# A change to a kernel

A Trainium2 kernel in raw Bass. Each change is traced through the code before it is run; then its result is given, and at the end why.

## The inputs

The reference program's inputs, by name, type and shape:

~~~text
x: float32 [3125, 128]
src: int32 [100000]
dst: int32 [100000]
edge_weight: float32 [100000]
L0_gnn_W1: float32 [3, 128, 128]
L0_gnn_b1: float32 [3, 128]
L0_gnn_W2: float32 [3, 128, 128]
L0_gnn_b2: float32 [3, 128]
L0_gnn_gamma: float32 [3, 128]
L0_gnn_beta: float32 [3, 128]
L1_gnn_W_in: float32 [128, 32]
L1_gnn_b_in: float32 [32]
L1_gnn_Wl0: float32 [32, 128]
L1_gnn_bl0: float32 [128]
L1_gnn_Wr0: float32 [32, 128]
L1_gnn_br0: float32 [128]
L1_gnn_att0: float32 [4, 32]
L1_gnn_bo0: float32 [128]
L1_gnn_g0: float32 [128]
L1_gnn_be0: float32 [128]
L1_gnn_Wl1: float32 [128, 128]
L1_gnn_bl1: float32 [128]
L1_gnn_Wr1: float32 [128, 128]
L1_gnn_br1: float32 [128]
L1_gnn_att1: float32 [4, 32]
L1_gnn_bo1: float32 [128]
L1_gnn_g1: float32 [128]
L1_gnn_be1: float32 [128]
L1_gnn_Wl2: float32 [128, 128]
L1_gnn_bl2: float32 [128]
L1_gnn_Wr2: float32 [128, 128]
L1_gnn_br2: float32 [128]
L1_gnn_att2: float32 [4, 32]
L1_gnn_bo2: float32 [128]
L1_gnn_g2: float32 [128]
L1_gnn_be2: float32 [128]
L1_gnn_W_out: float32 [128, 128]
L1_gnn_b_out: float32 [128]
L2_gnn_hyperedge_weight: float32 [625]
L2_gnn_W: float32 [128, 128]
L2_gnn_b: float32 [128]
L3_gnn_mW1: float32 [257, 128]
L3_gnn_mb1: float32 [128]
L3_gnn_mW2: float32 [128, 128]
L3_gnn_mb2: float32 [128]
L3_gnn_uW1: float32 [256, 128]
L3_gnn_ub1: float32 [128]
L3_gnn_ln_g: float32 [128]
L3_gnn_ln_b: float32 [128]
L3_gnn_uW2: float32 [128, 128]
L3_gnn_ub2: float32 [128]
~~~

## The kernel

This version passes the check below. Parts that the changes do not touch are left out, as marked.

~~~python
from contextlib import ExitStack
from itertools import count
import concourse.bass as bass
from concourse import mybir
F32 = mybir.dt.float32
BF16 = mybir.dt.bfloat16
F16 = mybir.dt.float16
I32 = mybir.dt.int32
ALU = mybir.AluOpType
ACT = mybir.ActivationFunctionType
AX_X = mybir.AxisListType.X
N = 3125
E = 100000
D = 128
HYPER = 625
HEADS, HID = 4, 32
P = 125
WIN = N // P
TILES = E // P
RROWS = 100
TPR = TILES // RROWS
HALF = 4
QUADS = TILES // HALF
RING = 20
STAGES = RING // HALF
HELD = 18
TEAMS = QUADS + WIN - 1
BLOCKS = 14
BSTEPS = TEAMS // BLOCKS
BT = BSTEPS * HALF
SIDE_BLOCKS = BLOCKS // 2
GROUP = BSTEPS // 4
# ... lines 33 to 35 left out
STEPS = TEAMS * HALF
PAIR = 2 * HALF
LOOPS = TEAMS // 2
AHEAD = 4
PAD = STEPS + AHEAD * HALF
ACCW = D + 2 * HEADS + 1
ROW = D + HEADS
BIG = 1.0e30
ROUND = 12582912.0
EPS = 1e-5
PICK = 4
PER = 4
# ... lines 48 to 58 stand in the diff
assert RING % PICK == 0 and FIRST <= GROUP and IDLE in (0, 1) and E // RROWS == 2 * HALF * P and FIRST + PER * LAST == PICKS and LAST < BLOCKS - 1
GROUPS = (WIN + 3) // 4
CHUNK = 261
SIDE = 2 * CHUNK
FIELDS = 6
COLS = FIELDS * SIDE
UNIT = 16
FIVE = 5
assert QUADS % RING == 0 and RING % HALF == 0 and TILES % HALF == 0
assert TEAMS == BLOCKS * BSTEPS and BSTEPS % AHEAD == 0 and GROUP * AHEAD == BSTEPS and BT <= 128
assert TEAMS % AHEAD == 0 and COLS >= N and UNIT ** FIELDS <= 2 ** 24 and WIN % FIVE == 0
assert STEPS % PAIR == 0 and WIN * P == N and TILES * P == E
class Link:
    def __init__(self, eng, sem):
        self.eng, self.sem, self.n = eng, sem, 0
# ... lines 74 to 77 left out
def each(ap, n):
    return ap.unsqueeze(2).broadcast_to([ap.shape[0], ap.shape[1], n])
def rows_of(ap, n):
    return ap.unsqueeze(1).broadcast_to([ap.shape[0], n, ap.shape[1]])
# ... lines 82 to 85 left out
class Scope:
# ... lines 87 to 99 left out
    def sb(self, name, shape, dt=F32):
        return self.ctx.enter_context(self.nc.sbuf_tensor(f"{name}_{self.stage}", shape, dt))
    def ps(self, name, shape, dt=F32):
        return self.ctx.enter_context(self.nc.psum_tensor(f"{name}_{self.stage}", shape, dt))
    def sem(self, name):
        self.used.append(self.nc.alloc_semaphore(f"{name}_{self.stage}"))
        return self.used[-1]
    def sems(self, name):
        return [self.sem(f"{name}{p}") for p in range(2)]
    def block(self):
        return self.ctx.enter_context(self.nc.Block())
PIECES = ((0, 112), (112, P))
def wide(eng, dst, src, sem):
    for lo, hi in PIECES:
        eng.dma_start(dst[lo:hi], src[lo:hi]).then_inc(sem, 16)
def load(nc, pairs):
    with Scope(nc) as sc:
# ... lines 117 to 119 left out
        def _(sp):
            for dst, src in pairs:
                sp.dma_start(dst, src, allow_slow_non_contiguous=dst.shape[0] * dst.shape[-1] < 1000).then_inc(loaded, 16)
            sp.wait_ge(loaded, 16 * len(pairs))
# ... lines 124 to 205 left out
def normalize(nc, y, eps, before=None, gain=None, shift=None, func=None, after=None, store=None):
    with Scope(nc) as sc:
# ... lines 208 to 213 left out
        stored = sc.sem("stored")
        block = sc.block()
        if store is not None:
            @block.sync
            def _(sp):
# ... lines 219 to 221 left out
                sp.wait_ge(stored, 16 * len(PIECES) * (WIN // FIVE))
# ... lines 223 to 316 left out
        for sem in pair:
            eng.sem_inc(sem, 1)
def before(i, unit=1):
# ... lines 320 to 322 left out
def landed(i, dmas=1):
    return 16 * dmas * (i + 1)
# ... lines 325 to 328 left out
    for sem in freed:
# ... lines 330 to 339 left out
def windows_of(nc, eng, g, k, n=AHEAD):
    return nc.values_load_multi_w_load_instructions(g.team_win[0:1, bass.ds(k + 1, n)], engines=(eng.engine,), min_val=0, max_val=WIN - 1,
                                                    skip_runtime_bounds_check_because="prepare counts them up from 0, one for each later window")[1]
# ... lines 343 to 353 left out
    for sem, count in values_ready:
# ... lines 355 to 361 left out
def neighbour_sums(nc, g, table, y):
    width = D + 1
    with Scope(nc) as sc:
# ... lines 365 to 371 left out
        fetched, staged, rows_in, made, summed, added = (sc.sems(x) for x in ("fetched", "staged", "rows_in", "made", "summed", "added"))
# ... lines 373 to 407 left out
def begin(eng, *sems):
    for sem in sems:
        eng.sem_inc(sem, AHEAD)
def after(k, lag=0):
    return k - lag + 1 + AHEAD
def gather_quads(pool, table, rows, now, held_up, staged, kept, rows_in, picks=()):
# ... lines 414 to 422 left out
def pass_quads(sp, g, now, staged, rows_in, here, kept, step_done, held, picks, lead, fetch, fetched, fetching):
    def stage(n, group):
        sp.dma_start(now[:, n, :], g.tile_src[:, bass.ds(HALF * HALF * group, HALF * HALF)]).then_inc(staged[n], 16)
    def free(quad):
        last = sp.value_load(g.quad_done[0:1, bass.ds(quad, 1)], min_val=1 + AHEAD, max_val=TEAMS + AHEAD)
        sp.wait_ge(step_done, last)
        sp.sem_inc(kept, 1)
    def quads(i):
        for q in range(RING):
# ... lines 432 to 435 left out
            if q in picks:
                hold(sp, rows_in[q], landed(i, HALF - 1), fetching)
                sp.wait_ge(fetched[picks.index(q)], landed(i, len(PIECES)))
# ... lines 439 to 468 left out
    def __init__(self, eng, sem, base=0):
        self.eng, self.sem, self.base, self.n = eng, sem, base, 0
# ... lines 471 to 478 left out
def attention(nc, g, table, xl, xr, ft, att, own_att, own_logit):
    SOFT = 37
    with Scope(nc) as sc:
# ... lines 482 to 495 left out
        nodes = sc.sb("nodes", [P, WIN])
        srcs = sc.sb("srcs", [P, GROUP * P], F16)
        hot_n = ft[0:P, :].rearrange("p (w e) -> p w e", e=P)
# ... lines 499 to 519 left out
        late = sums[:, 1, 256:256 + ROW]
        wide_srcs = turn[0:P, 0, 0:GROUP * P]
        held_up_too = sc.sem("held_up_too")
        srcs_in, laid, noded, mixed, evicted, stored, fetching, returned = (sc.sem(x) for x in ("srcs_in", "laid", "noded", "mixed", "evicted", "stored", "fetching", "returned"))
# ... lines 524 to 526 left out
        held_up, warm, own_ready, step, soft, here, kept, spread, reduced, scaled, summed = (sc.sem(x) for x in names)
# ... lines 528 to 537 left out
        def _(sp):
# ... lines 539 to 543 left out
            sp.wait_ge(mixed, len(CUTS) * (PICKS + 1))
# ... lines 545 to 547 left out
        def _(act):
            begin(act, made, tailed)
            act.copy(warmed[:, :], g.eps[0:P, :]).then_inc(warm, 1)
# ... lines 551 to 556 left out
            def widen(c, m, i, q):
                act.wait_ge(hot_in[q], landed(m))
                act.wait_ge(closed, after(c, 2))
                act.copy(hot32[:, q % 2, :], hot[:, q, :]).then_inc(made, 1)
                act.copy(values[:, q % 2, :, D:ACCW], tail[:, bass.ds(HALF * AHEAD * i + HALF * q, HALF), :]).then_inc(tailed, 1)
            flat_srcs = g.picked_src.rearrange("t e -> (t e)")
            def load_srcs(t, n=PER):
                act.dma_start(srcs[:, 0:n * P], flat_srcs[bass.ds(t * P, n * P)].partition_broadcast(P)).then_inc(srcs_in, 16)
            def lay(m, n=PER):
                act.wait_ge(srcs_in, landed(m))
                act.copy(wide_srcs[:, 0:n * P], srcs[:, 0:n * P]).then_inc(laid, 1)
            def store_picked(t, bank=mixture):
                act.wait_ge(mixed, len(CUTS) * (t + 2))
                if not (isinstance(t, int) and t == 0):
                    act.wait_ge(stored, landed(t - 1, len(PIECES)))
                act.copy(picked, bank).then_inc(evicted, 1)
                act.wait_ge(evicted, t + 1)
                wide(act, store[bass.ds(t, 1), :, :].rearrange("a p f -> (a p) f"), picked, stored)
# ... lines 575 to 586 left out
            act.wait_ge(laid, 1)
# ... lines 588 to 591 left out
            act.wait_ge(laid, 2)
# ... lines 593 to 612 left out
            def lay_next(b):
                lay(b + 1)
                act.wait_ge(laid, b + 2)
# ... lines 616 to 633 left out
            last = TEAMS - BSTEPS
# ... lines 635 to 643 left out
            for q in range(2):
                act.wait_ge(hot_t_in[q], landed(TEAMS // AHEAD))
            act.wait_ge(stored, landed(PICKS - 1, len(PIECES)))
            act.wait_ge(srcs_in, landed(LAST + 1))
        @block.tensor
        def _(pe):
            begin(pe, spread, closed)
            pe.sem_inc(mixed, len(CUTS))
            def spread_rows(k, m, q, source):
                p = q % 2
                quad, at, w = source
                own = [parts[:, part, bass.ds(w, 1), :].rearrange("p w f -> p (w f)") for part in range(3)]
                pe.wait_ge(hot_t_in[q], landed(m))
                pe.wait_ge(summed, after(k, 2))
                for j in range(HALF):
                    for part in range(3):
                        pe.matmul(zp[:, p, j, 0:ROW], hot_t[:, q, j * P:(j + 1) * P], own[part], start=part == 0 and j % 2 == 0, stop=False, skip_group_check=True)
                hold(pe, here, (quad & 255) + 1, held_up_too)
                for half in range(2):
                    ins = pe.matmul(zp[:, p, 2 * half:2 * half + 2, 0:ROW], g.ident[0:P, 0:P], rows[:, bass.ds(at, 1), 2 * half:2 * half + 2, :].rearrange("p a j f -> p (a j) f"),
                                    start=False, stop=True, skip_group_check=True)
                ins.then_inc(spread, 1)
# ... lines 666 to 674 left out
            def pick(t, r, bank=mixture):
                pe.wait_ge(noded, len(CUTS) * t + r + 1)
                if r == 0 and not (isinstance(t, int) and t == 0):
                    pe.wait_ge(evicted, t)
                for w in range(*CUTS[r]):
                    ins = pe.matmul(bank, hot_n[:, w, :], xr[:, w, :], start=w == 0, stop=w == WIN - 1)
                ins.then_inc(mixed, 1)
# ... lines 682 to 758 left out
        def _(dve):
            begin(dve, scaled, reduced, summed, weighted, accd)
            def point(t, i, r):
                lo, hi = CUTS[r]
                dve.wait_ge(mixed, len(CUTS) * t + r + 1)
                src = wide_srcs.rearrange("p (t e) -> p t e", e=P)[:, bass.ds(i, 1), :].broadcast_to([P, hi - lo, P])
                dve.tensor_tensor(hot_n[:, lo:hi, :], src, each(nodes[:, lo:hi], P), ALU.is_equal).then_inc(noded, 1)
# ... lines 766 to 768 left out
            dve.wait_ge(laid, 1)
# ... lines 770 to 804 left out
            def weigh(c, i, q, at):
                dve.wait_ge(closed, after(c, 2))
                dve.tensor_tensor(values[:, q % 2, :, 0:D].rearrange("p j (h c) -> p j h c", h=HEADS),
                                  rows[:, bass.ds(at, 1), :, 0:D].rearrange("p a j (h c) -> p (a j) h c", h=HEADS),
                                  tail[:, bass.ds(HALF * AHEAD * i + HALF * q, HALF), 0:HEADS].unsqueeze(3).broadcast_to([P, HALF, HEADS, HID]), ALU.mult).then_inc(weighted, 1)
# ... lines 810 to 814 left out
            def softmax(b):
# ... lines 816 to 852 left out
                first = g.first[:, bass.ds(BT * b, BT)]
# ... lines 854 to 872 left out
            dve.wait_ge(laid, 2)
# ... lines 874 to 877 left out
            def both(b, i, picking):
                first = isinstance(i, int) and i == 0
                for q in range(AHEAD):
                    k = BSTEPS * b + AHEAD * i + q
                    c = k - BSTEPS
                    if picking:
                        choose(b, i, q)
                    for stage, _ in enumerate(logits(k, i, q)):
                        if stage == 0:
                            if q == 0:
                                pairs = step_pairs(nc, dve, g, c)
                            weigh(c, i, q, pairs[q][0])
                        elif q > 1 or not first:
                            add_team(c - 2, (q - 2) % AHEAD, pairs[q][1])
            def rest_of(b, picking):
                with dve.Fori(1, GROUP) as i:
                    both(b, i, picking)
                ws = windows_of(nc, dve, g, BSTEPS * b - 2, 2)
                for q in range(2):
                    add_team(BSTEPS * b - 2 + q, q + 2, ws[q])
                softmax(b)
            with dve.Fori(1, LAST) as b:
                if IDLE == 0:
                    dve.wait_ge(laid, b + 2)
                both(b, 0, IDLE == 0)
                if IDLE:
                    dve.wait_ge(laid, b + 2)
                rest_of(b, True)
            with dve.Fori(LAST, BLOCKS) as b:
                both(b, 0, False)
                rest_of(b, False)
            last = TEAMS - BSTEPS
            def close(i):
                pairs = step_pairs(nc, dve, g, last + AHEAD * i)
                for q in range(AHEAD):
                    c = last + AHEAD * i + q
                    weigh(c, i, q, pairs[q][0])
                    if q > 1 or not isinstance(i, int):
                        add_team(c - 2, (q - 2) % AHEAD, pairs[q][1])
            close(0)
            with dve.Fori(1, GROUP) as i:
                close(i)
            ws = windows_of(nc, dve, g, TEAMS - 2, 2)
            for q in range(2):
                add_team(TEAMS - 2 + q, q + 2, ws[q])
def message_sums(nc, g, table, at, pa, pb):
# ... lines 924 to 930 stand in the diff
        hot = sc.sb("hot", [P, AHEAD, HALF * P], BF16)
        hot_t = sc.sb("hot_t", [P + 3, AHEAD, HALF * P], BF16)
        onehot = sc.sb("onehot", [P, AHEAD, HALF, P])
        own_parts = sc.sb("own_parts", [P + 3, 3, WIN, D], BF16)
# ... lines 935 to 942 stand in the diff
        z, values, picked = (flat[:, e - n:e] for n, e in zip(places, ends_at))
        z = z.rearrange("p (a j f) -> p a j f", a=2, f=D)
        values = values.rearrange("p (a j f) -> p a j f", a=2, f=width)
        picked = picked.rearrange("p (a f) -> p a f", a=2)
# ... lines 947 to 958 stand in the diff
        hot_in, hot_t_in, ew_in = ([sc.sem(f"{x}{q}") for q in range(AHEAD)] for x in ("hot_in", "hot_t_in", "ew_in"))
        block = sc.block()
        batches = TEAMS // steps
        @block.gpsimd
        def _(pool):
            gather_quads(pool, table, rows, now, held_up, staged, kept, rows_in, OFTEN)
        @block.sync
        def _(sp):
            def fetch(i, q):
                n = OFTEN.index(q)
                sp.wait_ge(stored[n % 2], before(len(OFTEN) // 2 * i + n // 2 + 1, 16 * len(PIECES)))
                wide(sp, rows[:, q, HALF - 1, :], g.more_rows[bass.ds(len(OFTEN) * i + n, 1), :, :].rearrange("a p f -> (a p) f"), fetched[n])
            pass_quads(sp, g, now, staged, rows_in, here, kept, added, HALF, OFTEN, 1, fetch, fetched, fetching)
        @block.scalar
        def _(act):
            begin(act, made, active)
            prime(act, stored)
# ... lines 976 to 982 left out
            def widen(k, m, q):
                act.wait_ge(hot_in[q], landed(m))
                act.wait_ge(summed, after(k, AHEAD))
                for j in range(HALF):
                    ins = act.activation(onehot[:, q, j, :], hot[:, q, j * P:(j + 1) * P], ACT.Identity, scale=g.ew[:, bass.ds(HALF * k + j, 1)])
                ins.then_inc(made, 1)
            def apply(k, p):
                act.wait_ge(added, after(k))
# ... lines 991 to 1055 stand in the diff
            pe.sem_inc(mixed, 2)
            def spread_rows(k, m, q, w):
                p = q % 2
                pe.wait_ge(hot_t_in[q], landed(m))
                pe.wait_ge(ew_in[q], landed(m))
                pe.wait_ge(added, after(k, 2))
                for j in range(HALF):
                    for part in range(3):
                        ins = pe.matmul(zp[:, p, j, :], hot_t[:, q, j * P:(j + 1) * P], own_parts[:, part, bass.ds(w, 1), :].rearrange("p w f -> p (w f)"),
                                        start=part == 0 and j == 0, stop=part == 2, skip_group_check=True)
                ins.then_inc(spread, 1)
            def pick(t, p, r):
                lo, hi = halves[r]
                pe.wait_ge(noded, 2 * t + r + 1)
                if r == 0:
                    pe.wait_ge(evicted, t + 1)
                for w in range(lo, hi):
                    ins = pe.matmul(mixture[:, p, 0:3 * D], hot_n[:, w, :], row_parts[:, w, :, :].rearrange("p k f -> p (k f)"), start=w == 0, stop=w == WIN - 1)
                ins.then_inc(mixed, 1)
            def sum_team(k, q):
                pe.wait_ge(made, after(k))
                pe.wait_ge(active, after(k))
                pe.wait_ge(accd, after(k, 2))
# ... lines 1079 to 1093 stand in the diff
            for t in range(SET):
                for r in range(2):
# ... lines 1096 to 1107 stand in the diff
            begin(dve, added, accd)
            dve.sem_inc(evicted, 2)
            link = Link(dve, step)
            link(dve.tensor_scalar(nodes[:, :], g.iota[0:P, 0:WIN], float(P), g.lane[:, :], ALU.mult, ALU.add))
            link(dve.tensor_scalar(nodes[:, :], nodes[:, :], float(-(N // 2)), None, ALU.add))
            for w in range(0, WIN, FIVE):
                rest = pa[:, w:w + FIVE, :]
                for k in range(3):
                    link(dve.tensor_copy(row_parts[:, w:w + FIVE, k, :], rest))
                    if k < 2:
# ... lines 1118 to 1135 stand in the diff
                    link(dve.tensor_copy(own_parts[:, k, w:w + FIVE, :], rest))
                    if k < 2:
                        link(dve.tensor_tensor(left[:, :, :], rest, own_parts[:, k, w:w + FIVE, :], ALU.subtract))
                    rest = left[:, :, :]
# ... lines 1140 to 1151 stand in the diff
                row = g.acc[:, bass.ds(w, 1), 0:width]
                dve.tensor_tensor(row, row, sums[:, p:p + 1, 0:width], ALU.add).then_inc(accd, 1)
            def add_rows(k, p, quad, slot):
                dve.wait_ge(here, (quad & 255) + 1)
# ... lines 1156 to 1191 stand in the diff
    for k, n in chunks:
        at = slice(512 * k, 512 * k + n)
        if plus is None:
            ins = dve.tensor_copy(out[:, at], bank[:, k, 0:n])
        else:
            ins = dve.tensor_tensor(out[:, at], bank[:, k, 0:n], plus[:, at], ALU.add)
        if taken is not None:
            ins.then_inc(taken, 1)
def scatter_to_sources(nc, g, table, y, out, plus, first=None):
    wide = N + 1
    chunks = [(k, min(512, N - 512 * k)) for k in range((N + 511) // 512)]
    with Scope(nc) as sc:
# ... lines 1204 to 1208 left out
        nodes = sc.sb("nodes", [P, wide], F16)
        hot = sc.sb("hot", [P, 2, wide], BF16)
        zero = sc.sb("zero", [P, 512], BF16)
        bank = sc.ps("bank", [128, len(chunks), 512])
        cleared, finished, noded = sc.sem("cleared"), sc.sem("finished"), sc.sem("noded")
        taken, flat_ready = sc.sem("taken"), sc.sem("flat_ready")
        flat = sc.ps("flat", [P, 512])
        tabled = sc.sem("tabled")
        fetched, staged, rows_in, hot_made, hot_used = (sc.sems(x) for x in ("fetched", "staged", "rows_in", "hot_made", "hot_used"))
        cut = [sc.sems(f"cut{k}") for k in range(3)]
        left = [sc.sems(f"left{k}") for k in range(2)]
# ... lines 1220 to 1226 left out
        def _(pool):
            with pool.If(many_pairs(pool, g)):
                prime(pool, fetched, staged)
                pool.iota(nodes[:, :], pattern=[[1, wide]], base=-(N // 2), channel_multiplier=0,
                          allow_small_or_imprecise_dtypes=True).then_inc(noded, 1)
                pool.wait_ge(tabled, 16)
                with pool.Fori(0, LOOPS) as i:
# ... lines 1234 to 1236 left out
        def _(dve):
            with dve.If(many_pairs(dve, g)):
                prime(dve, hot_made, *cut, *left)
                dve.memset(zero[:, :], 0.0).then_inc(cleared, 1)
                dve.wait_ge(noded, 1)
                with dve.Fori(0, LOOPS) as i:
                    for p in range(2):
                        row = rows[:, p, :, :]
                        dve.wait_ge(rows_in[p], landed(i, HALF))
# ... lines 1246 to 1253 left out
                        for j in range(HALF):
                            b, use = j % 2, HALF * i + 2 * p + j // 2
                            dve.wait_ge(hot_used[b], use + 3)
                            dve.tensor_scalar(hot[:, b, :], nodes[:, :], g.src_key[:, bass.ds(PAIR * i + HALF * p + j, 1)], None,
                                              ALU.is_equal).then_inc(hot_made[b], 1)
# ... lines 1259 to 1291 left out
def count_pairs(nc, g, counts, loads):
    EIGHT, LEAD = 2 * AHEAD, AHEAD
    ROUNDS = TEAMS // EIGHT
    with Scope(nc) as sc:
        nodes = sc.sb("nodes", [P, SIDE], F16)
# ... lines 1297 to 1306 left out
        noded, drawn, cleared, hot_made, loaded, hot_t_made, turned, placed, held_up, held_up_too = (sc.sem(x) for x in names)
        hot_used, copied, slots_in = (sc.sems(x) for x in ("hot_used", "copied", "slots_in"))
# ... lines 1309 to 1311 left out
        kept = lambda i: before(i, 16 * len(PIECES))
        turned_by = lambda k, lag=0: k - lag + 1 + EIGHT
        @block.sync
        def _(sp):
            for dst, src in loads:
                sp.dma_start(dst, src, allow_slow_non_contiguous=dst.shape[0] * dst.shape[-1] < 1000).then_inc(loaded, 16)
# ... lines 1318 to 1336 left out
            for n in range(EIGHT // 2):
                sp.wait_ge(hot_t_kept[n], kept(ROUNDS))
                sp.wait_ge(hot_kept[n], kept(ROUNDS))
            sp.wait_ge(loaded, 16 * len(loads))
        @block.gpsimd
        def _(pool):
            def load_slots(i, h):
                pool.dma_start(spread_slots[:, AHEAD * h:AHEAD * (h + 1), :].rearrange("p a n -> p (a n)"),
                               flat_slots[bass.ds(HALF * P * (EIGHT * i + AHEAD * h), AHEAD * HALF * P)].partition_broadcast(P)).then_inc(slots_in[h], 16)
            for h in range(2):
                load_slots(0, h)
            pool.iota(nodes[:, :], pattern=[[1, SIDE]], base=0, channel_multiplier=0,
                      allow_small_or_imprecise_dtypes=True).then_inc(noded, 1)
# ... lines 1350 to 1354 left out
        def _(dve):
# ... lines 1356 to 1358 left out
            dve.wait_ge(noded, 1)
            def make_hot_t(i, p):
                i, p = i + p // EIGHT, p % EIGHT
                if p % AHEAD == 0:
                    dve.wait_ge(slots_in[p // AHEAD], landed(i))
                if p % 2 == 0:
                    dve.wait_ge(hot_t_kept[p // 2], kept(i))
                dve.wait_ge(turned, turned_by(EIGHT * i + p, EIGHT))
                dve.tensor_scalar(hot_t[:, p, :], spread_slots[:, p, :], g.lane[:, :], None, ALU.is_equal).then_inc(hot_t_made, 1)
            def make_hot(i, p):
                k = EIGHT * i + p
                dve.wait_ge(hot_used[1], after(k, AHEAD))
                for j in range(HALF):
                    s = bass.ds(HALF * k + j, 1)
                    dve.tensor_scalar(hot[:, p % AHEAD, j, :], nodes[:, :], g.src_lo[:, s], g.src_unit[:, s],
                                      ALU.is_equal, ALU.mult).then_inc(hot_made, 1)
# ... lines 1375 to 1424 left out
        def _(act):
# ... lines 1426 to 1428 left out
            def place(i, p):
                i, p = i + p // EIGHT, p % EIGHT
                k = EIGHT * i + p
                if p % 2 == 0:
                    act.wait_ge(hot_kept[p // 2], kept(i))
                act.wait_ge(hot_used[1], after(k, AHEAD))
                act.wait_ge(turned, turned_by(k))
                act.copy(hot_dst[:, p, :].rearrange("p (j n) -> p j n", n=P), back[:, p % AHEAD, 0:HALF, 0:P]).then_inc(placed, 1)
# ... lines 1437 to 1443 left out
            with act.Fori(0, ROUNDS - 1) as i:
                for p in range(EIGHT):
                    if p == 0:
                        ws = windows_of(nc, act, g, EIGHT * i, EIGHT)
                    place(i, p + 1)
                    keep_counts(EIGHT * i + p, ws[p])
            for p in range(EIGHT):
                if p == 0:
                    ws = windows_of(nc, act, g, TEAMS - EIGHT, EIGHT)
# ... lines 1453 to 1455 left out
def sums_from_counts(nc, g, pairs, counts, weight, x, out, plus):
    low = HYPER // P
    chunks = [(k, min(512, N - 512 * k)) for k in range((N + 511) // 512)]
    RISE, KEEP, KINDS = 6, 6, 5
    TOP = FIELDS - 1
    with Scope(nc) as sc:
# ... lines 1462 to 1480 left out
        stored = [sc.sem(f"stored{r}") for r in range(KEEP)]
# ... lines 1482 to 1487 left out
        def _(sp):
            sp.dma_start(hw[:, 0:low, :], weight.rearrange("(w p a) -> p w a", p=P, a=1), allow_slow_non_contiguous=True).then_inc(hw_in, 16)
            sp.dma_start(hw[:, low, :], weight[HYPER - 1:HYPER].partition_broadcast(P), allow_slow_non_contiguous=True).then_inc(hw_in, 16)
# ... lines 1491 to 1493 left out
            for r in range(KEEP):
                sp.wait_ge(stored[r], 16 * len(PIECES) * len(range(r, WIN, KEEP)))
# ... lines 1496 to 1553 left out
        def _(act):
            act.wait_ge(biased, 1)
            for t in range(WIN + TOP - 1):
                for w, f in in_hand(t):
                    if f == TOP and w >= KEEP:
                        act.wait_ge(stored[w % KEEP], 16 * len(PIECES) * (w // KEEP))
# ... lines 1560 to 1583 left out
def cut_rows(dve, link, y, rest, parts, cut, count=WIN):
# ... lines 1585 to 1592 left out
def sums_to_sources(nc, g, table, pairs, y, out, plus=None, count=WIN, meanwhile=None):
# ... lines 1594 to 1636 left out
def sums_to_hyperedges(nc, g, table, pairs, y):
    low = HYPER // P
    with Scope(nc) as sc:
# ... lines 1640 to 1650 left out
        at = lambda w: sums[:, w // 4, (w % 4) * D:(w % 4 + 1) * D]
# ... lines 1652 to 1668 left out
        def _(pe):
# ... lines 1670 to 1689 left out
            pe.matmul(at(4), zero[:, 0:P], zero[:, 0:D], start=False, stop=True, skip_group_check=True).then_inc(finished, 1)
        @block.scalar
        def _(act):
            prime(act, copied)
            with act.Fori(0, WIN // FIVE) as i:
                for b in range(FIVE):
                    act.wait_ge(turned[b], i + 1)
                    act.wait_ge(used[b], before(i))
                    act.copy(counts_t[:, b, :].rearrange("p (w n) -> p w n", n=P), turn[:, b, 0:low, 0:P]).then_inc(copied[b], 1)
# ... lines 1699 to 1701 left out
def prepare(nc, g, sc, src, dst, edge_weight, x, nodes):
# ... lines 1703 to 1708 left out
    g.first = sc.sb("first", [P, PAD])
# ... lines 1710 to 1717 left out
    steps = sc.sb("steps", [P, TEAMS + 2], I32)
# ... lines 1719 to 1725 left out
    g.picked_src = nc.dram_tensor("picked_src", (PICKS + PER, P), F16, kind="Internal").ap()
    g.more_src = nc.dram_tensor("more_src", (MORE, P), F16, kind="Internal").ap()
# ... lines 1728 to 1730 left out
    with Scope(nc) as s1:
# ... lines 1732 to 1740 left out
        ones = s1.sb("ones", [RROWS, P])
        thousand = s1.sb("thousand", [RROWS, 1])
        previous = s1.sb("previous", [RROWS, 1])
        bounds = s1.sb("bounds", [RROWS, LATER])
        below, reached, border = (s1.sb(k, [RROWS, LATER]) for k in ("below", "reached", "border"))
# ... lines 1746 to 1750 left out
        team_past, quad_past = s1.sb("team_past", [LATER, TEAMS], BF16), s1.sb("quad_past", [LATER, QUADS], BF16)
        ones16 = s1.sb("ones16", [LATER, P], BF16)
        eight = s1.sb("eight", [P, 1])
        pick = s1.sb("pick", [RROWS, TPR, STEPS], BF16)
# ... lines 1755 to 1761 left out
        tile_src = s1.sb("tile_src", [P, TILES + RING * HALF], I32)
        quad = s1.sb("quad", [P, TEAMS])
        slot = s1.sb("slot_", [P, TEAMS])
        over = s1.sb("over", [P, QUADS])
        slot_rows = s1.sb("slot_rows", [SIXTY, FIFTEEN, P], F16)
        src16 = s1.sb("src16", [RROWS, 2, P], F16)
        with Scope(nc) as s2:
            names = ("dst_in", "pre_in", "src_in", "ew_in", "pre_set", "zeroed", "drawn", "step", "bordered", "totalled", "compared", "summed")
            dst_in, pre_in, src_in, ew_in, pre_set, zeroed, drawn, step, bordered, totalled, compared, summed = (s2.sem(k) for k in names)
            names = ("sourced", "src_cut", "dst_parted", "src_parted", "ew_cut", "ew_left", "natural", "tiled", "picks", "picked", "kept", "x_in", "slotted", "rows_turned", "rows_kept", "tabled", "halved")
            sourced, src_cut, dst_parted, src_parted, ew_cut, ew_left, natural, tiled, picks, picked, kept, x_in, slotted, rows_turned, rows_kept, tabled, halved = (s2.sem(k) for k in names)
            bank = s2.ps("bank", [P, 8, 512])
            border_rows = bank[0:LATER, 4:6, 0:rlen // 2]
            has_border, rows_below = bank[0:LATER, 0, 0:1], bank[0:LATER, 0, 1:2]
            teams_past, quads_past = bank[:, 1, 0:TEAMS], bank[:, 1, 256:256 + QUADS]
# ... lines 1777 to 1779 left out
            def _(sp):
                sp.dma_start(dst_i[:, :], dst.rearrange("(r l) -> r l", l=rlen)).then_inc(dst_in, 16)
                sp.dma_start(pre_i[1:RROWS, :], dst[rlen - 1:E - 1].rearrange("(r l) -> r l", l=rlen)).then_inc(pre_in, 16)
                sp.dma_start(pre_i[0:1, 1:rlen], dst[0:rlen - 1].rearrange("(r l) -> r l", r=1)).then_inc(pre_in, 16)
                sp.dma_start(src_i[:, :], src.rearrange("(r l) -> r l", l=rlen)).then_inc(src_in, 16)
                sp.dma_start(ew_row[:, :], edge_weight.rearrange("(r l) -> r l", l=rlen)).then_inc(ew_in, 16)
                wide(sp, x[:, :, :], by_window(nodes), x_in)
# ... lines 1787 to 1799 stand in the diff
                pool.memset(pre_i[0:1, 0:1], -1).then_inc(pre_set, 1)
                pool.memset(g.ident[:, :], 0.0).then_inc(zeroed, 1)
                for out, pattern, base, by in ((bounds, [[P, LATER]], P, 0), (bound, [[0, 1]], P, P), (later, [[0, 1]], 1, 1), (teams, [[1, TEAMS]], 0, 0),
                                               (eight, [[0, 1]], 0, TPR), (tile, [[1, STEPS]], 0, 0), (g.iota, [[1, P]], 0, 0), (g.lane, [[0, 1]], 0, 1)):
                    pool.iota(out[:, :], pattern=pattern, base=base, channel_multiplier=by,
# ... lines 1805 to 1809 left out
            def _(act):
                act.wait_ge(sourced, 1)
                act.copy(src_parts[0][:, :], src_row[:, :]).then_inc(src_cut, 1)
                act.wait_ge(ew_in, 16)
                act.copy(ew_parts[0][:, :], ew_row[:, :]).then_inc(ew_cut, 1)
                for k in range(1, 3):
                    act.wait_ge(ew_left, k)
                    act.copy(ew_parts[k][:, :], ew_rest[k - 1][:, :]).then_inc(ew_cut, 1)
                for m in range(0, FIFTEEN, 4):
                    n = min(4, FIFTEEN - m)
                    act.wait_ge(rows_turned, m // 8 + 1)
                    act.copy(slot_rows[:, m:m + n, :], bank[0:SIXTY, m // 4 % 2, 0:n * P].rearrange("p (m l) -> p m l", l=P)).then_inc(rows_kept, 1)
# ... lines 1822 to 1825 left out
            def _(dve):
# ... lines 1827 to 1832 left out
                for t, v in ((g.slot, -1.0), (g.first, 0.0), (g.ew, 0.0), (g.key, -1.0), (g.src_lo, -2000.0), (g.src_unit, 1.0), (g.src_key, -9000.0)):
# ... lines 1834 to 1842 left out
                last = dst_row[:, rlen - 1:rlen]
                link(dve.tensor_scalar(below[:, :], bounds[:, :], last, None, ALU.is_gt))
# ... lines 1845 to 1876 left out
                for b8 in range(TPR):
                    dve.tensor_scalar(pick[:, b8, :], tile[0:RROWS, :], float(b8), None, ALU.is_equal).then_inc(picks, 1)
# ... lines 1879 to 1921 left out
                lo, key, field = g.src_lo[:, 0:STEPS], g.src_key[:, 0:STEPS], got[:, :]
# ... lines 1923 to 1973 left out
def prepare_runs(nc, g, sc):
# ... lines 1975 to 1981 left out
    with Scope(nc) as s1:
# ... lines 1983 to 1987 left out
        step, turned, taken, cols_ready, cols_turned, kept = (s1.sem(x) for x in ("step", "turned", "taken", "cols_ready", "cols_turned", "kept"))
        block = s1.block()
        @block.sync
        def _(sp):
# ... lines 1992 to 1994 left out
            sp.wait_ge(kept, 16 * len(PIECES) * (TURNED - TEAMS))
# ... lines 1996 to 2040 left out
def layer0(nc, g, a, x, table, pairs):
    with Scope(nc) as sc:
# ... lines 2043 to 2047 left out
        loads = [(w1[:, :, :], a["L0_gnn_W1"].rearrange("l i o -> i l o")), (w2[:, :, :], a["L0_gnn_W2"].rearrange("l i o -> i l o"))]
# ... lines 2049 to 2088 left out
def attention_rows(nc, g, i, k, ft, w, att_w, bias, late, own, table, xr, xl, loads):
    per = 3
    groups = [range(v, min(v + per, WIN)) for v in range(0, WIN, per)]
    with Scope(nc) as sc:
        mixed = sc.sb("mixed", [D, D])
# ... lines 2094 to 2097 left out
        def _(sp):
            sp.dma_start(g.features, ft[:, :]).then_inc(moved, 16)
            for dst, src in loads:
                sp.dma_start(dst, src, allow_slow_non_contiguous=True).then_inc(loaded, 16)
# ... lines 2102 to 2105 left out
            sp.wait_ge(loaded, 16 * len(loads))
# ... lines 2107 to 2138 left out
def layer1(nc, g, a, x, table):
# ... lines 2140 to 2145 left out
    with Scope(nc) as sc:
# ... lines 2147 to 2153 left out
        late = sc.sb("late", [P, D])
# ... lines 2155 to 2232 left out
def layer2(nc, g, a, x, table, pairs):
    low = HYPER // P
    with Scope(nc) as sc:
# ... lines 2236 to 2243 left out
        last = sc.sb("last", [P, P])
# ... lines 2245 to 2255 left out
        scatter_to_sources(nc, g, table, he, ft, None, first=(g.weight[:, :], g.beyond[:, :]))
# ... lines 2257 to 2285 left out
        with Scope(nc) as s1:
            turned = s1.sb("turned", [128, P])
            across = s1.ps("across", [128, 2, 512])
            spread, taken, mixed = (s1.sem(k) for k in ("spread", "taken", "mixed"))
# ... lines 2290 to 2306 left out
        sums_to_sources(nc, g, table, pairs, he, ft, count=low, meanwhile=far_edges)
# ... lines 2308 to 2313 left out
def layer3(nc, g, a, x, table, out):
    with Scope(nc) as sc:
        at = sc.sb("at", [128, N])
# ... lines 2317 to 2381 left out
def layer3_rows(nc, g, ft, m1, u1, m2, mb1, ub1, mb2, pa, pb, own, joint, each_edge, table):
    with Scope(nc) as sc:
# ... lines 2384 to 2386 left out
        summed, taken, stored, moved, step, joined, spread, ready = (sc.sem(x) for x in ("summed", "taken", "stored", "moved", "step", "joined", "spread", "ready"))
# ... lines 2388 to 2428 left out
def program(nc, a, out, upto=4):
# ... lines 2430 to 2435 left out
    pairs = nc.dram_tensor("pairs", (WIN, P, COLS), BF16, kind="Internal").ap()
# ... lines 2437 to 2469 left out
~~~

## The check

Each version is built for the chip and then run in the instruction-level simulator with its race detector on. The run must end, and the outputs must be finite and agree with the reference within bounds. A version can fail by a data race, a semaphore race, a deadlock, NaN or inf, wrong values, a read of memory that it has not written, or a refusal by the build. The simulator fills memory that was never written with NaN and refuses most reads of bytes that still belong to an earlier tile.

## Change 1, to the kernel above

~~~diff
--- before.py
+++ after.py
@@ -48,11 +48,13 @@
 FIRST = 2
 PICKS = QUADS // PICK
 PICKED = tuple(range(PICK - 1, RING, PICK))
-EVERY = 2
-MORE = QUADS // EVERY
-OFTEN = tuple(range(EVERY - 1, RING, EVERY))
-SET = AHEAD
+TURN = 10
+CHOSEN = (1, 2, 4, 5, 7, 8, 9)
+OFTEN = tuple(q for q in range(RING) if q % TURN in CHOSEN)
+MORE = len(OFTEN) * (QUADS // RING)
+SET = 5
 SETS = MORE // SET
+HALVES = ((0,), (1,), (2,), (3, 4), (5,), (6,), (7,), (8, 9))
 CUTS = ((0, 9), (9, 17), (17, WIN))
 LAST = (PICKS - FIRST) // PER
 IDLE = GROUP - PER
@@ -924,7 +926,7 @@
     width = D + 1
     halves = ((0, 13), (13, WIN))
     steps = 2 * AHEAD
-    assert MORE == SET * SETS and SETS < TEAMS // steps - 2 and len(OFTEN) % 2 == 0 and 3 * D <= 512 and SET * P <= 512 and N <= 2 * (N - FIVE * D)
+    assert MORE == SET * SETS and SETS == TEAMS // steps and SETS % 2 == 0 and len(OFTEN) % 2 == 0 and 3 * D <= 512 and N + 2 * SET * P < 2 * (N - FIVE * D)
     with Scope(nc) as sc:
         rows = sc.sb("rows", [P, RING, HALF, D])
         now = sc.sb("now", [P, STAGES, HALF * HALF], I32)
@@ -935,8 +937,8 @@
         row_parts = sc.sb("row_parts", [P, WIN, 3, D], BF16)
         left = at[:, N - FIVE * D:N].rearrange("p (w f) -> p w f", f=D)
         nodes = sc.sb("nodes", [P, WIN])
-        srcs = sc.sb("srcs", [P, SET * P], F16)
         hot_n = at.bitcast(BF16)[0:P, 0:WIN * P].rearrange("p (w e) -> p w e", e=P)
+        srcs = at.bitcast(F16)[0:P, N + 1:N + 1 + 2 * SET * P].rearrange("p (a t e) -> p a t e", a=2, e=P)
         flat = pb[0:P, :, :].rearrange("p w f -> p (w f)")
         places = (2 * HALF * D, 2 * HALF * width, 2 * D)
         ends_at = [sum(places[:n + 1]) for n in range(len(places))]
@@ -947,12 +949,12 @@
         zp = sc.ps("zp", [P, 2, HALF, D])
         sums = sc.ps("sums", [P, 2, 512])
         mixture = sc.ps("mixture", [P, 2, 512])
-        spread_srcs = sc.ps("spread_srcs", [P, 512])
+        spread_nodes = sc.ps("spread_nodes", [P, 512])
         kept, here = sc.sem("kept"), sc.sem("here")
         names = ("held_up", "step", "own_ready", "rows_ready", "made", "spread", "added", "active", "summed", "accd")
         held_up, step, own_ready, rows_ready, made, spread, added, active, summed, accd = (sc.sem(x) for x in names)
-        srcs_in, laid, noded, mixed, evicted, fetching = (sc.sem(x) for x in ("srcs_in", "laid", "noded", "mixed", "evicted", "fetching"))
-        stored = sc.sems("stored")
+        noded, mixed, evicted, fetching = (sc.sem(x) for x in ("noded", "mixed", "evicted", "fetching"))
+        stored, srcs_in = sc.sems("stored"), sc.sems("srcs_in")
         fetched = [sc.sem(f"fetched{n}") for n in range(len(OFTEN))]
         rows_in = [sc.sem(f"rows_in{q}") for q in range(RING)]
         staged = [sc.sem(f"staged{n}") for n in range(STAGES)]
@@ -991,65 +993,57 @@
                 act.wait_ge(summed, after(k, 2))
                 act.activation(values[:, p, :, 0:D], z[:, p, :, :], ACT.Silu).then_inc(active, 1)
             flat_srcs = g.more_src.rearrange("t e -> (t e)")
-            def load_srcs(s):
-                act.dma_start(srcs[:, :], flat_srcs[bass.ds(SET * P * s, SET * P)].partition_broadcast(P)).then_inc(srcs_in, 16)
-            def lay(s):
-                act.wait_ge(srcs_in, landed(s))
-                if not (isinstance(s, int) and s == 0):
-                    act.wait_ge(noded, 2 * SET * s)
-                act.copy(spread_srcs[:, 0:SET * P], srcs[:, :]).then_inc(laid, 1)
-            def load_next(s):
-                act.wait_ge(laid, s)
-                load_srcs(s)
+            def load_srcs(s, p):
+                if not (isinstance(s, int) and s < 2):
+                    act.wait_ge(noded, 2 * SET * (s - 1))
+                act.dma_start(srcs[:, p, :, :].rearrange("p t e -> p (t e)"), flat_srcs[bass.ds(SET * P * s, SET * P)].partition_broadcast(P)).then_inc(srcs_in[p], 16)
             def store_picked(t, p):
                 act.wait_ge(evicted, t + 1 + 2)
                 wide(act, g.more_rows[bass.ds(t, 1), :, :].rearrange("a p f -> (a p) f"), picked[:, p, :], stored[p])
             def four_quads(k):
                 return step_quads(nc, act, g, k)[0]
-            def batch(b, storing=True, laying=True, loading=True, late=None, last=False):
-                for i in range(2):
-                    first = steps * b + AHEAD * i
-                    if not (last and i == 1):
+            def batch(i, odd, loading=True, storing=True, last=False):
+                b, s = 2 * i + odd, 2 * i + odd + 1
+                for h in range(2):
+                    first = steps * b + AHEAD * h
+                    if not (last and h == 1):
                         quads = four_quads(first + AHEAD - 1)
                     for q in range(AHEAD):
-                        k, e = first + q, AHEAD * i + q
+                        k, e = first + q, AHEAD * h + q
                         apply(k, q % 2)
                         if not (last and e >= steps - 3):
                             load_spread(k + 3, (q + 3) % AHEAD, quads[q])
                         if not (last and e >= steps - 2):
-                            widen(k + 2, 2 * b + i + (q + 2) // AHEAD, (q + 2) % AHEAD)
+                            widen(k + 2, 2 * b + h + (q + 2) // AHEAD, (q + 2) % AHEAD)
                         if not (last and e >= steps - AHEAD):
                             load_hot(k + AHEAD, q)
-                        if storing and e % 2:
-                            store_picked(SET * (b + 1) + e // 2 - 1, (e // 2 + 1) % 2)
-                        if late is not None and e == 1:
-                            store_picked(late, late % 2)
-                        if laying and e == steps - 2:
-                            lay(b + 2)
-                        if laying and loading and e == steps - 1:
-                            load_next(b + 3)
-            load_srcs(0)
+                        if e < 2:
+                            store_picked(SET * (s - 1) + e + 3, (odd + e + 1) % 2)
+                        if storing and e in (3, 5, 6):
+                            j = (3, 5, 6).index(e)
+                            store_picked(SET * s + j, (odd + 1 + j) % 2)
+                        if loading and e == steps - 1:
+                            load_srcs(s + 2, 1 - odd)
+            for s in range(2):
+                load_srcs(s, s)
             for q in range(AHEAD):
                 load_hot(q, q)
             quads = four_quads(0)
             for q in range(3):
                 load_spread(q, q, quads[q])
-            lay(0)
-            load_next(1)
             for q in range(2):
                 widen(q, 0, q)
-            lay(1)
-            load_next(2)
-            for t in range(SET - 1):
+            for t in range(3):
                 store_picked(t, t % 2)
-            with act.Fori(0, SETS - 3) as b:
-                batch(b)
-            batch(SETS - 3, loading=False)
-            batch(SETS - 2, laying=False)
-            batch(SETS - 1, storing=False, laying=False, late=MORE - 1)
-            with act.Fori(SETS, batches - 1) as b:
-                batch(b, storing=False, laying=False)
-            batch(batches - 1, storing=False, laying=False, last=True)
+            load_srcs(2, 0)
+            pairs = batches // 2
+            with act.Fori(0, pairs - 2) as i:
+                for odd in range(2):
+                    batch(i, odd)
+            batch(pairs - 2, 0)
+            batch(pairs - 2, 1, loading=False)
+            batch(pairs - 1, 0, loading=False)
+            batch(pairs - 1, 1, loading=False, storing=False, last=True)
         @block.tensor
         def _(pe):
             begin(pe, spread, summed)
@@ -1079,15 +1073,16 @@
                 for j in range(HALF):
                     ins = pe.matmul(sums[:, q % 2, 0:width], onehot[:, q, j, :], values[:, q % 2, j, :], start=j == 0, stop=j == HALF - 1)
                 ins.then_inc(summed, 1)
-            def batch(b, first=False, picking=True, last=False):
-                for i in range(2):
-                    ws = windows_of(nc, pe, g, steps * b + AHEAD * i + 1)
+            def batch(i, odd, first=False, picking=True, last=False):
+                b = 2 * i + odd
+                for h in range(2):
+                    ws = windows_of(nc, pe, g, steps * b + AHEAD * h + 1)
                     for q in range(AHEAD):
-                        k, e = steps * b + AHEAD * i + q, AHEAD * i + q
+                        k, e = steps * b + AHEAD * h + q, AHEAD * h + q
                         if not (last and e == steps - 1):
-                            spread_rows(k + 1, 2 * b + i + (q + 1) // AHEAD, (q + 1) % AHEAD, ws[q])
-                        if picking:
-                            pick(SET * (b + 1) + e // 2, e // 2 % 2, e % 2)
+                            spread_rows(k + 1, 2 * b + h + (q + 1) // AHEAD, (q + 1) % AHEAD, ws[q])
+                        for n in HALVES[e] if picking else ():
+                            pick(SET * (b + 1) + n // 2, (odd + 1 + n // 2) % 2, n % 2)
                         if not (first and e == 0):
                             sum_team(k - 1, (q - 1) % AHEAD)
             pe.wait_ge(rows_ready, 1)
@@ -1096,12 +1091,14 @@
                     pick(t, t % 2, r)
             pe.wait_ge(own_ready, 1)
             spread_rows(0, 0, 0, windows_of(nc, pe, g, 0, 2)[0])
-            batch(0, first=True)
-            with pe.Fori(1, SETS - 1) as b:
-                batch(b)
-            with pe.Fori(SETS - 1, batches - 1) as b:
-                batch(b, picking=False)
-            batch(batches - 1, picking=False, last=True)
+            batch(0, 0, first=True)
+            batch(0, 1)
+            pairs = batches // 2
+            with pe.Fori(1, pairs - 1) as i:
+                for odd in range(2):
+                    batch(i, odd)
+            batch(pairs - 1, 0)
+            batch(pairs - 1, 1, picking=False, last=True)
             sum_team(TEAMS - 1, AHEAD - 1)
         @block.vector
         def _(dve):
@@ -1118,18 +1115,21 @@
                         link(dve.tensor_tensor(left[0:P, :, :], rest, row_parts[:, w:w + FIVE, k, :], ALU.subtract))
                     rest = left[0:P, :, :]
             dve.sem_inc(rows_ready, 1)
-            def point(t, j, r):
+            def point(s, odd, n, loads=0):
+                j, r = n // 2, n % 2
                 lo, hi = halves[r]
-                dve.wait_ge(mixed, 2 * t + r + 1)
-                src = spread_srcs[:, j * P:(j + 1) * P].unsqueeze(1).broadcast_to([P, hi - lo, P])
-                dve.tensor_tensor(hot_n[:, lo:hi, :], src, each(nodes[:, lo:hi], P), ALU.is_equal).then_inc(noded, 1)
+                if n == 0:
+                    dve.wait_ge(srcs_in[odd], landed(loads))
+                dve.wait_ge(mixed, 2 * SET * s + n + 1)
+                src = srcs[:, odd, j:j + 1, :].broadcast_to([P, hi - lo, P])
+                dve.tensor_tensor(hot_n[:, lo:hi, :], src, each(spread_nodes[:, lo:hi], P), ALU.is_equal).then_inc(noded, 1)
             def evict(t, m, p):
                 dve.wait_ge(mixed, 2 * t + 4)
                 dve.wait_ge(stored[p], before(m, 16 * len(PIECES)))
                 dve.tensor_reduce(picked[:, p, :], mixture[:, p, 0:3 * D].rearrange("p (k f) -> p f k", k=3), AX_X, ALU.add).then_inc(evicted, 1)
-            dve.wait_ge(laid, 1)
-            for r in range(2):
-                point(0, 0, r)
+            link(dve.tensor_copy(spread_nodes[:, 0:WIN], nodes[:, :]))
+            for n in range(2):
+                point(0, 0, n)
             for w in range(0, WIN, FIVE):
                 rest = pb[:, w:w + FIVE, :]
                 for k in range(3):
@@ -1140,12 +1140,11 @@
             link(dve.memset(values[:, :, :, D:width], 1.0))
             link(dve.memset(g.acc[:, :, :], 0.0))
             dve.sem_inc(own_ready, 1)
-            for t in range(1, SET):
-                for r in range(2):
-                    point(t, t, r)
-                evict(t - 1, (t - 1) // 2, (t - 1) % 2)
-            dve.wait_ge(laid, 2)
-            point(SET, 0, 0)
+            for n in range(2, 2 * SET):
+                point(0, 0, n)
+                if n % 2:
+                    evict(n // 2 - 1, (n // 2 - 1) // 2, (n // 2 - 1) % 2)
+            point(1, 1, 0)
             def add_team(k, p, w):
                 dve.wait_ge(summed, after(k))
                 dve.wait_ge(accd, after(k, 1))
@@ -1156,36 +1155,38 @@
                 dve.wait_ge(spread, after(k))
                 dve.wait_ge(active, after(k, 2))
                 dve.tensor_tensor(z[:, p, :, :], zp[:, p, :, :], rows[:, bass.ds(slot, 1), :, :].rearrange("p a j f -> p (a j) f"), ALU.add).then_inc(added, 1)
-            def batch(b, first=False, pointing=True, more=True, evicting=True, late=None):
-                for i in range(2):
-                    k0 = steps * b + AHEAD * i
+            def batch(i, odd, first=False, pointing=True, more=True):
+                b, s = 2 * i + odd, 2 * i + odd + 1
+                for h in range(2):
+                    k0 = steps * b + AHEAD * h
                     quads, slots = step_quads(nc, dve, g, k0)
-                    if not (first and i == 0):
+                    if not (first and h == 0):
                         ws = windows_of(nc, dve, g, k0 - 2)
                     else:
                         ws = (None, None, *windows_of(nc, dve, g, 0, 2))
                     for q in range(AHEAD):
-                        k, e = k0 + q, AHEAD * i + q
+                        k, e = k0 + q, AHEAD * h + q
                         add_rows(k, q % 2, quads[q], slots[q])
                         if pointing and e < steps - 1:
-                            point(SET * (b + 1) + (e + 1) // 2, (e + 1) // 2, (e + 1) % 2)
+                            for n in HALVES[e + 1]:
+                                point(s, 1 - odd, n)
                         elif pointing and more:
-                            dve.wait_ge(laid, b + 3)
-                            point(SET * (b + 2), 0, 0)
-                        if evicting and e % 2 == 0:
-                            t = e // 2 - 1
-                            evict(SET * (b + 1) + t, 2 * (b + 1) + t // 2, t % 2)
-                        if late is not None and e == 0:
-                            evict(late, late // 2, late % 2)
+                            point(s + 1, odd, 0, i + 1)
+                        if e == 0:
+                            evict(SET * s - 1, SET * i + (SET * odd + SET - 1) // 2, odd % 2)
+                        elif pointing and e in (2, 4, 5, 7):
+                            j = (2, 4, 5, 7).index(e)
+                            evict(SET * s + j, SET * i + (SET * odd + SET + j) // 2, (odd + 1 + j) % 2)
                         if not (first and e < 2):
                             add_team(k - 2, q % 2, ws[q])
-            batch(0, first=True)
-            with dve.Fori(1, SETS - 2) as b:
-                batch(b)
-            batch(SETS - 2, more=False)
-            batch(SETS - 1, pointing=False, evicting=False, late=MORE - 1)
-            with dve.Fori(SETS, batches) as b:
-                batch(b, pointing=False, evicting=False)
+            pairs = batches // 2
+            batch(0, 0, first=True)
+            batch(0, 1)
+            with dve.Fori(1, pairs - 1) as i:
+                for odd in range(2):
+                    batch(i, odd)
+            batch(pairs - 1, 0, more=False)
+            batch(pairs - 1, 1, pointing=False)
             for k in range(TEAMS - 2, TEAMS):
                 add_team(k, k % 2, window_of(dve, g, k))
 def take_sums(dve, bank, chunks, plus, out, taken=None):
@@ -1787,13 +1788,14 @@
                 sp.wait_ge(halved, 1)
                 sp.dma_start(g.picked_src[0:PICKS, :], src16[1:RROWS:2, 1, :]).then_inc(kept, 16)
                 sp.dma_start(g.picked_src[PICKS:PICKS + PER, :], src16[0:PER, 0, :]).then_inc(kept, 16)
-                sp.dma_start(g.more_src, src16[:, 1, :]).then_inc(kept, 16)
+                for n, q in enumerate(CHOSEN):
+                    sp.dma_start(g.more_src[n:MORE:len(CHOSEN), :], src16[q // 2:RROWS:TURN // 2, q % 2, :]).then_inc(kept, 16)
                 sp.wait_ge(tiled, 1)
                 sp.dma_start(g.tile_src, tile_src[:, :]).then_inc(kept, 16)
                 sp.wait_ge(ew_cut, 3)
                 for k in range(3):
                     sp.dma_start(g.ew_rows[k, :].rearrange("(r l) -> r l", l=rlen), ew_parts[k][:, :]).then_inc(kept, 16)
-                sp.wait_ge(kept, 16 * 7)
+                sp.wait_ge(kept, 16 * (len(CHOSEN) + 6))
                 sp.wait_ge(x_in, 16 * len(PIECES))
             @block.gpsimd
             def _(pool):
~~~

### Trace

1. Hunks in order.
 - Constants: `OFTEN` becomes every ring slot q with q % 10 in `CHOSEN`. `MORE`, `SET`, `SETS` change and `HALVES` is new.
 - `message_sums` assert changes. `srcs` becomes a two-buffer F16 view of `at`.
 - PSUM `spread_srcs` becomes `spread_nodes`; `laid` goes, and `srcs_in` and `stored` are pairs.
 - Scalar: `load_srcs`, `store_picked` slots and batches in pairs. Tensor: picks follow `HALVES`. Vector: `point`, `evict` and batches are rewritten.
 - `prepare`: seven DMAs into `g.more_src`, and the `kept` total changes.

2. Constants. QUADS=200, TEAMS=224, steps=8, batches=28. `OFTEN` has 14 entries (1,2,4,5,7,8,9,11,12,14,15,17,18,19). MORE=14*10=140, SETS=28=224/8, even. The byte assert reads 3125+1250=4375 < 2*(3125-640)=4970, so it holds.

3. Do the views inside `at` overlap? `hot_n` covers bytes 0 to 6250. `srcs` covers 6252 to 8752. `left` starts at 4*2485=9940. They are disjoint, and 6252 is a multiple of 2. The first loads come at block start, but no other printed access in this scope touches 6252..8752.

4. Operands of `point`: `src` is SBUF fp16 with shape [P,1,P] broadcast to [P,13,P] or [P,12,P]; the other input is one PSUM tensor; the output is bf16 in SBUF. One PSUM input is allowed on VectorE. Mixed input dtypes already occur in `left` = fp32 minus bf16. `spread_nodes` is written by `link(dve.tensor_copy(spread_nodes[:, 0:WIN], nodes[:, :]))` before the first point. The body of `Link` is left out. PSUM: 2+2+2+1 banks in the printed allocations, as before. Only VectorE touches the last bank.

5. `prepare`. Row r of `src16` holds quads 2r and 2r+1 (1000 edges per row). `src16[q // 2:RROWS:5, q % 2, :]` gives quads q+10m, 20 rows, into `g.more_src[n:140:7]`, also 20 rows. Index t=7m+n matches `len(OFTEN)*i+n`. Whether plane 0 holds the last tile of even quads is in left-out lines; `src16[0:PER, 0, :]` is already read after `halved`. DMA count: 2+7+1+3=13=`len(CHOSEN)+6`.

6. Source double buffer. Set s is in buffer s%2. ScalarE loads sets 0 and 1, then `load_srcs(2, 0)` waits `noded` >= 10, which means all ten points of set 0. Batch 0, e=7, loads set 3 into buffer 1 after `noded` >= 20, which is sets 0 and 1. Batch b loads set b+3 after 10(b+2).
 Reader: batch 0 points set 2 with `srcs_in[0]` landed(1), the second load of that buffer; batch 1 points set 3 with `srcs_in[1]` landed(1); batch 2 uses landed(2). Last load: b=24 loads set 27, and b=25 onward has `loading=False`. Each load is consumed by VectorE before the next on its semaphore can be issued. The reuse is ordered.

7. Is `hot_n` overwritten while read? `point` waits `mixed` >= 10s+n+1. `mixed` starts at 2, so this is completion of picks up to index 10s+n-2, the last reader of that half. `pick` waits `noded` >= 10s+n+1, the matching point.

8. Can the three queues lock in a batch? VectorE at e points `HALVES[e+1]`; PE at e picks `HALVES[e]`.
 - DVE e=2 points 3 and 4, needing picks 1 and 2 (PE e=1, 2). PE e=3 picks 3 and 4; pick 4 needs evict(5s), done at DVE e=2 after pick 1.
 - DVE e=4 evicts 5s+1 after pick 3 (PE e=3). DVE e=5 evicts 5s+2 after pick 5 (PE e=4). PE e=5 pick 6 needs evict 5s+1.
 - DVE e=6 points 8 and 9, needing picks 6 and 7 (PE e=5, 6). PE e=7 picks 8 and 9; pick 8 needs evict 5s+2.
 - DVE e=7 points the next 0 after pick 8, then evicts 5s+3 after pick 7. PE at the next e=0 needs exactly that evict, and pick 2 at e=2 needs evict 5s+4 from e=0.
 Of VectorE's counts, PE `spread_rows(k+1)` waits only for `added` for k-1, so PE e can run beside DVE e. No cycle appears.

9. Stores. Evict t needs store t-2. ScalarE stores 5s-2 at e=0, 5s-1 at e=1, then 5s, 5s+1, 5s+2 at e=3, 5, 6. Evicts 5s, 5s+1, 5s+2, 5s+3 at e=2, 4, 5, 7 need stores 5s-2 (e=0), 5s-1 (e=1), 5s (e=3), 5s+1 (e=5). Evict 5s+4 at the next e=0 needs 5s+2 (e=6). Each comes earlier.
 Parities: batch 0 stores t=3 from slot 1 and t=4 from slot 0; t=5 uses slot 1. For odd=1, t=8 uses (1+0+1)%2=0. Evict counts: t=10i+9 gives m=5i+4, equal to t//2. The last batch evicts 139 and stores 138 and 139.

10. Prologue. VectorE points 2..9 and evicts 0..3. Evicts 2 and 3 need stores 0 and 1, which ScalarE issues before it waits for evict 2. `load_srcs(2, 0)` then needs point 9, which needs pick 7 and evict 2. `point(1, 1, 0)` needs pick 8 (t=4), whose evict 2 is done. `own_ready` precedes evict 0, so `picked` inside `pb` is not written while `pb` is being cut.

11. Suspicion: production is only 5 tiles per 8 teams while quads want 7 per 10. Can `here` starve? Stores issuable before `add_rows(8b+e)`: 5b+3, +4, +5, +5, +6, +6, +7, +8 for e=0..7, at least 0.625k+2.875. Windows average 4000 edges, 8 quads, so quad 8j is reached near team 9j-1. Taking one quad of lead, need is at most 0.7(8j+1)+0.7=5.6j+1.4, against supply of at least 5.625j+2.25. Early: team 8 with quad 8 needs 7 and 8 exist. For evenly spread destinations it holds with a small margin; a strongly skewed graph could exhaust it, and the input is not printed.

12. SP fetch: `before(len(OFTEN) // 2 * i + n // 2 + 1, ...)` is 7i+n//2+1, store t=14i+n with parity n%2, since 14i is even. `fetched` has 14 semaphores indexed by `picks.index(q)`. Adjacent picks (1,2) are new, and the lead logic in `pass_quads` is left out. The printed part uses `q in picks` and `picks.index(q)`.

13. Ends of loops: PE batches 0..26 pick sets 1..27 and batch 27 none. VectorE batch 26 has `more=False`, batch 27 `pointing=False`. Totals are 280 points, 280 picks, 140 evicts and 140 stores, and SP fetches 14*10=140.

14. Weighing: the riskiest new access is the DMA refill of `srcs` inside `at`, closed by `act.wait_ge(noded, 2 * SET * (s - 1))` and the `srcs_in[odd]` wait. The remaining doubt is starvation in step 11 and the unseen fetch lead in step 12. The printed lines show no fault, so a pass is forecast.

Verdict before the run: it passes the check (chance of passing: 77 in 100).

### Result

The version passed the check. It also gave the right result on a Trainium2 chip.

## Why change 1 passed

A near version failed with a semaphore race:

~~~text
SemaphoreRace: DVE (I-39304) waits for semaphore $140 srcs_in_66 >= 16, which can be met by Activation (I-34273) (incremented it to 16) and also by Activation (I-34274) (incremented it to 32): on hardware the wait may pass after either.
~~~

From that version to this one:

~~~diff
--- before.py
+++ after.py
@@ -954,6 +954,6 @@
         names = ("held_up", "step", "own_ready", "rows_ready", "made", "spread", "added", "active", "summed", "accd")
         held_up, step, own_ready, rows_ready, made, spread, added, active, summed, accd = (sc.sem(x) for x in names)
-        srcs_in, noded, mixed, evicted, fetching = (sc.sem(x) for x in ("srcs_in", "noded", "mixed", "evicted", "fetching"))
-        stored = sc.sems("stored")
+        noded, mixed, evicted, fetching = (sc.sem(x) for x in ("noded", "mixed", "evicted", "fetching"))
+        stored, srcs_in = sc.sems("stored"), sc.sems("srcs_in")
         fetched = [sc.sem(f"fetched{n}") for n in range(len(OFTEN))]
         rows_in = [sc.sem(f"rows_in{q}") for q in range(RING)]
@@ -997,5 +997,5 @@
                 if not (isinstance(s, int) and s < 2):
                     act.wait_ge(noded, 2 * SET * (s - 1))
-                act.dma_start(srcs[:, p, :, :].rearrange("p t e -> p (t e)"), flat_srcs[bass.ds(SET * P * s, SET * P)].partition_broadcast(P)).then_inc(srcs_in, 16)
+                act.dma_start(srcs[:, p, :, :].rearrange("p t e -> p (t e)"), flat_srcs[bass.ds(SET * P * s, SET * P)].partition_broadcast(P)).then_inc(srcs_in[p], 16)
             def store_picked(t, p):
                 act.wait_ge(evicted, t + 1 + 2)
@@ -1034,7 +1034,7 @@
             for q in range(2):
                 widen(q, 0, q)
-            load_srcs(2, 0)
             for t in range(3):
                 store_picked(t, t % 2)
+            load_srcs(2, 0)
             pairs = batches // 2
             with act.Fori(0, pairs - 2) as i:
@@ -1116,9 +1116,9 @@
                     rest = left[0:P, :, :]
             dve.sem_inc(rows_ready, 1)
-            def point(s, odd, n):
+            def point(s, odd, n, loads=0):
                 j, r = n // 2, n % 2
                 lo, hi = halves[r]
                 if n == 0:
-                    dve.wait_ge(srcs_in, landed(s))
+                    dve.wait_ge(srcs_in[odd], landed(loads))
                 dve.wait_ge(mixed, 2 * SET * s + n + 1)
                 src = srcs[:, odd, j:j + 1, :].broadcast_to([P, hi - lo, P])
@@ -1172,5 +1172,5 @@
                                 point(s, 1 - odd, n)
                         elif pointing and more:
-                            point(s + 1, odd, 0)
+                            point(s + 1, odd, 0, i + 1)
                         if e == 0:
                             evict(SET * s - 1, SET * i + (SET * odd + SET - 1) // 2, odd % 2)
~~~

The fragile place is the start of the scalar queue: `for s in range(2): load_srcs(s, s)` puts two source DMAs in flight, since `s < 2` skips the `noded` wait. In the near version both incremented one `srcs_in`. The message names I-34273 and I-34274, with I-39304 waiting for 16; the counts 16 and 32 mark the first two loads on `srcs_in`, those of sets 0 and 1, and `landed(0)` = 16 marks the first `point` wait. Set 1 could satisfy the wait meant for set 0.

Here `.then_inc(srcs_in[p], 16)` gives each buffer its own semaphore, and `dve.wait_ge(srcs_in[odd], landed(loads))` counts only that buffer's loads. Set 2, the next on `srcs_in[0]`, waits for `noded` >= 10, which VectorE reaches only after waiting for set 0 at 16. Set 3 waits for 20, after set 1's wait. Later sets repeat this: `landed(i + 1)` asks 32 for sets 2 and 3 and 48 for set 4.

The deciding rule is in the message, and the Trainium skill's DMA page agrees: each DMA engine that a transfer uses adds its own +1 as its share lands, so two DMAs in flight on one semaphore can fill the count between them before the first has landed. The earlier kernel used one `srcs_in`, but `load_next` waited on `laid`, hence on the previous load.

The trace in hindsight. The forecast was right. Step 6 decided it: "Each load is consumed by VectorE before the next on its semaphore can be issued", with the reuse waits at `noded` 10 and 20 recounted correctly. The chip result settles, for the test's input, the doubt of step 11: the supply of stored tiles did not run out. A strongly skewed graph was not run. Steps 4, 5 and 12 leaned on left-out lines (`Link`, the planes of `src16`, the fetch lead in `pass_quads`); the correct result settles these for this input as well.

To carry over. When a single staging buffer becomes two with both loads issued up front, check that each in-flight DMA that is waited for alone has its own semaphore, and that the next load on that semaphore is ordered after the consumer's wait for the previous one, or after the previous load's own increments.
